# A change to a kernel

A Trainium2 kernel in Tile for eight cores. Each change is traced through the code before it is run; then its result is given, and at the end why.

## The inputs

From the reference program:

~~~python
kernel_name = 'mk_xattn_seq_d1_seqx_r4_59430a'
~~~

The reference program's inputs, by name, type and shape, before any split over the cores:

~~~text
x: bfloat16 [32, 128, 512]
ctx_2048: bfloat16 [32, 128, 512]
mask_1x1xSxS2_fc1: bfloat16 [1, 1, 128, 128]
mask_Bx1xSxS2_ff1: bfloat16 [32, 1, 128, 128]
L0_xattn_ln1_s: bfloat16 [512]
L0_xattn_ln1_b: bfloat16 [512]
L0_xattn_w_qkv: bfloat16 [512, 1536]
L0_xattn_b_qkv: bfloat16 [1536]
L0_xattn_w_ao: bfloat16 [512, 512]
L0_xattn_b_ao: bfloat16 [512]
L0_xattn_ln2_s: bfloat16 [512]
L0_xattn_ln2_b: bfloat16 [512]
L0_xattn_w_q: bfloat16 [512, 512]
L0_xattn_b_q: bfloat16 [512]
L0_xattn_w_kv: bfloat16 [512, 1024]
L0_xattn_b_kv: bfloat16 [1024]
L0_xattn_w_co: bfloat16 [512, 512]
L0_xattn_b_co: bfloat16 [512]
L0_xattn_ln3_s: bfloat16 [512]
L0_xattn_ln3_b: bfloat16 [512]
L0_xattn_w1: bfloat16 [512, 2048]
L0_xattn_b1: bfloat16 [2048]
L0_xattn_w2: bfloat16 [2048, 512]
L0_xattn_b2: bfloat16 [512]
~~~

## The kernel

This version passes the check below.

~~~python
import concourse.bass as bass
import concourse.tile as tile
from concourse import mybir
from concourse.masks import make_identity
from concourse.replica_groups import get_dma_mask_from_physical, logical_to_physical_core_id
F32 = mybir.dt.float32
BF = mybir.dt.bfloat16
A = mybir.AluOpType
AF = mybir.ActivationFunctionType
P = 128
H = 512
NH = 16
HD = 32
NB = 4
C4 = 4
EPS = 1e-5
SHIFT = 10000.0
INV = 1.0 / (HD ** 0.5)
_SH = ("core_a", "core_b", "hbm")
def input_shard_spec():
    return {
        "x": (_SH, None, None),
        "ctx_2048": (_SH, None, None),
        "mask_Bx1xSxS2_ff1": (_SH, None, None, None),
    }
ROWS = [[("L0_xattn_ln1_s", 4), ("L0_xattn_ln1_b", 4), ("L0_xattn_b_qkv", 12)],
        [("L0_xattn_ln2_s", 4), ("L0_xattn_ln2_b", 4), ("L0_xattn_ln3_s", 4), ("L0_xattn_ln3_b", 4), ("L0_xattn_b_q", 4),
         ("L0_xattn_b_kv", 8), ("L0_xattn_b1", 16)]]
class _Buf:
    def __init__(self, tag, bufs, make):
        self.tag, self.bufs, self.make = tag, bufs, make
        self.users, self.tile, self.given = [], None, False
class _Op:
    __slots__ = ("eng", "cost", "fn", "deps", "allocs", "prio", "start", "end", "left", "succ", "lat")
class _Plan:
    def __init__(self):
        self.ops, self.last_w, self.readers = [], {}, {}
        self.prio = 0
    def add(self, eng, cost, fn, rd=(), wr=(), after=(), lat=0.0):
        op = _Op()
        op.eng, op.cost, op.fn, op.prio, op.start, op.lat = eng, cost, fn, (self.prio, len(self.ops)), None, lat
        deps, op.allocs = set(after), []
        for k in (*rd, *wr):
            b = k[0] if isinstance(k, tuple) and isinstance(k[0], _Buf) else k
            if isinstance(b, _Buf):
                if b not in op.allocs:
                    op.allocs.append(b)
                    b.users.append(op)
        for k in rd:
            deps.update(self.last_w.get(k, ()))
            self.readers.setdefault(k, []).append(op)
        for k in wr:
            deps.update(self.last_w.get(k, ()))
            deps.update(self.readers.pop(k, ()))
            self.last_w[k] = [op]
        deps.discard(op)
        op.deps = deps
        self.ops.append(op)
        return op
    def emit(self):
        free, given, order = {}, {}, []
        dma_free = 0.0
        for op in self.ops:
            op.succ = []
        for op in self.ops:
            op.left = len(op.deps)
            for d in op.deps:
                d.succ.append(op)
        ready = [op for op in self.ops if not op.left]
        while ready:
            best = {}
            for op in ready:
                t = free.get(op.eng, 0.0)
                blocked = False
                for d in op.deps:
                    t = max(t, d.end if d.eng == op.eng else d.end + 0.2)
                for b in op.allocs:
                    if b.given:
                        continue
                    if b.tag == "mm" and any(d.start is None for u in b.users for d in u.deps if d not in b.users):
                        blocked = True
                        break
                    g = given.get(b.tag, [])
                    if len(g) >= b.bufs:
                        for u in g[-b.bufs].users:
                            if u.start is None:
                                blocked = True
                                break
                            t = max(t, u.end + (0.0 if u.eng == op.eng else 0.2))
                    if blocked:
                        break
                if blocked:
                    continue
                best.setdefault(op.eng, []).append((t, op))
            if not best:
                def nm(o): return f"{o.prio[0]}.{o.eng}.{o.cost:.2f}"
                L=[]
                for op in ready:
                    for b in op.allocs:
                        g=given.get(b.tag,[])
                        if not b.given and len(g)>=b.bufs:
                            L.append(nm(op)+" wants "+b.tag+" held until "+str([nm(u)+"("+",".join(nm(d) for d in u.deps if d.start is None)+")" for u in g[-b.bufs].users if u.start is None]))
                raise AssertionError("\n".join(L))
            assert best
            pick = None
            for eng, cand in best.items():
                t0 = max(min(t for t, _ in cand), free.get(eng, 0.0))
                t, op = min(((t, op) for t, op in cand if t <= t0 + 0.03), key=lambda c: c[1].prio)
                if pick is None or t < pick[0]:
                    pick = (t, op)
            t, op = pick
            op.start = t
            free[op.eng] = t + op.cost
            op.end = t + op.cost
            if op.lat:
                dma_free = max(dma_free, t + 1.0) + op.lat
                op.end = dma_free + 0.9
            for b in op.allocs:
                if not b.given:
                    b.given = True
                    given.setdefault(b.tag, []).append(b)
            order.append(op)
            ready.remove(op)
            for n in op.succ:
                n.left -= 1
                if not n.left:
                    ready.append(n)
        assert len(order) == len(self.ops)
        order.sort(key=lambda o: o.start)
        import collections
        bz=collections.Counter()
        for o in order: bz[o.eng]+=o.cost
        print("PLAN end", max(o.end for o in order), dict(bz))
        st=collections.OrderedDict()
        for o in order: st.setdefault(o.prio[0],[]).append(o)
        for p in sorted(st): print(p, "%.1f-%.1f"%(st[p][0].start,max(o.end for o in st[p])), end="; ")
        print()
        for op in order:
            for b in op.allocs:
                b.tile = b.tile or b.make()
            op.fn()
def kernel(tc, ins, outs):
    nc = tc.nc
    x_d, e_d = ins["x"], ins["ctx_2048"]
    W = {k[len("L0_xattn_"):]: v for k, v in ins.items() if k.startswith("L0_xattn_")}
    out_d = outs[0]
    import contextlib
    with contextlib.ExitStack() as es:
        const = es.enter_context(tc.tile_pool(name="const", bufs=1))
        work = es.enter_context(tc.tile_pool(name="work", bufs=2))
        psS = es.enter_context(tc.tile_pool(name="psS", bufs=1, space=bass.MemoryType.PSUM))
        psM = es.enter_context(tc.tile_pool(name="psM", bufs=4, space=bass.MemoryType.PSUM))
        plan = _Plan()
        add = plan.add
        COL = 0.55e-3
        def buf(tag, shape, dtype, bufs):
            return _Buf(tag, bufs, lambda: work.tile(shape, dtype, name=tag, bufs=bufs))
        def mm(shape=(P, H), dtype=F32):
            return _Buf("mm", 4, lambda: psM.tile(list(shape), dtype, name="mm"))
        ident = const.tile([P, P], BF, name="ident")
        mhalf = const.tile([P, 1], F32, name="mhalf")
        hund = const.tile([P, H], BF, name="hund")
        sv1 = [const.tile([P, NH, HD + 1], BF, name=f"sv{b}") for b in range(NB)]
        cv1 = [const.tile([P, NH, HD + 1], BF, name=f"cv{b}") for b in range(NB)]
        add("Pool", 0.6, lambda: make_identity(nc, ident[:]), wr=["ident"])
        add("Pool", 0.1, lambda: nc.gpsimd.memset(mhalf[:], -0.5), wr=["mhalf"])
        add("DVE", 0.6, lambda: nc.vector.memset(hund[:], 100.0), wr=["hund"])
        def ones():
            for t in (*sv1, *cv1):
                nc.vector.memset(t[:, :, HD:HD + 1], 1.0)
        add("DVE", 0.2, ones, wr=["ones"])
        def warm():
            wps = psS.tile([P, H], F32, name="S0")
            for i in range(9):
                nc.tensor.matmul(wps[:], lhsT=hund[:, 0:P], rhs=hund[:], start=True, stop=True)
        add("PE", 4.0, warm, rd=["hund"])
        xt = const.tile([P, NB, H], BF, name="xt")
        enc = const.tile([P, NB, H], BF, name="enc")
        encT = const.tile([P, C4, NB, P], BF, name="encT")
        off = {}
        vrows = []
        for k, rows in enumerate(ROWS):
            n_rows = sum(n for _, n in rows)
            vrows.append((const.tile([n_rows, P], BF, name=f"vrow{k}"), const.tile([P, n_rows], F32, name=f"vcol{k}"), n_rows))
            r = 0
            for name, n in rows:
                off[name[len("L0_xattn_"):]] = (k, r)
                r += n
        def col(name, i, n=1):
            k, o = off[name]
            return vrows[k][1][:, o + i:o + i + n]
        def row_load(k, name, n, q):
            r = off[name[len("L0_xattn_"):]][1]
            q.dma_start(out=vrows[k][0][r:r + n, :], in_=ins[name].rearrange("(n p) -> n p", p=P))
        def load(mb, fn, key, eng="SP", cost=0.4, after=()):
            add(eng, cost, fn, wr=[key], lat=mb * 3.15, after=after)
        late = []
        def x_load(b):
            load(0.125, lambda: nc.sync.dma_start(out=xt[:, b, :], in_=x_d[b]), ("x", b))
        x_load(0)
        for name, n in ROWS[0]:
            load(0.01, lambda name=name, n=n: row_load(0, name, n, nc.scalar), name, "ACT")
        w_t = {}
        def w_load(key, name, lo, c0, c1, kc, n):
            t = w_t.get(key)
            if t is None:
                t = w_t[key] = const.tile([P, kc, n], BF, name="w_" + key)
            src = W[name].rearrange("(c p) n -> p c n", p=P)
            return t, src
        def w_piece(key, name, lo=0, after=()):
            t, src = w_load(key, name, lo, 0, C4, C4, H)
            load(0.5, lambda: nc.sync.dma_start(out=t[:], in_=src[:, :, lo:lo + H]), key, after=after)
        def w1_piece(i, after=()):
            t, src = w_load("w1", "w1", 0, 0, C4, C4, 4 * H)
            load(0.5, lambda: nc.sync.dma_start(out=t[:, :, i * H:(i + 1) * H], in_=src[:, :, i * H:(i + 1) * H]), ("w1", i), after=after)
        def w2_piece(i, after=()):
            t, src = w_load("w2", "w2", 0, 0, C4, 16, H)
            load(0.5, lambda: nc.sync.dma_start(out=t[:, 4 * i:4 * i + 4, :], in_=src[:, 4 * i:4 * i + 4, :]), ("w2", i), after=after)
        load(0.5, lambda: nc.sync.dma_start(out=enc[:], in_=e_d[:].rearrange("b p f -> p b f")), "enc")
        w_piece("ck", "w_kv", 0)
        w_piece("sq", "w_qkv", 0)
        w_piece("sk", "w_qkv", H)
        x_load(1)
        w_piece("sv", "w_qkv", 2 * H)
        x_load(2)
        x_load(3)
        w_piece("cv", "w_kv", H)
        w_piece("ao", "w_ao")
        mself = const.tile([P, P], BF, name="mself")
        mcross = const.tile([P, NB, P], BF, name="mcross")
        bcast = {}
        def bcast_load(name):
            t = bcast[name] = const.tile([P, H], BF, name=name + "_bc")
            load(0.12, lambda: nc.gpsimd.dma_start(out=t[:], in_=W[name][:].unsqueeze(0).to_broadcast([P, H])), name + "_bc", "Pool", 0.6)
        bq = {n: const.tile([P, 4], F32, name=n + "_s") for n in ("b_qkv", "b_q")}
        def vec_table(k, bname):
            vrow, vcol, n_rows = vrows[k]
            t = mm((P, n_rows), BF)
            add("PE", 0.1, lambda: nc.tensor.transpose(t.tile[:], vrow[:], ident[0:n_rows, 0:n_rows]),
                rd=["ident"] + [name for name, _ in ROWS[k]], wr=[t])
            def fin():
                nc.vector.tensor_copy(vcol[:], t.tile[:])
                nc.vector.tensor_single_scalar(out=bq[bname][:], in_=col(bname, 0, 4), scalar=INV, op=A.mult)
            add("DVE", 0.3, fin, rd=[t], wr=[f"vcol{k}"])
        def layernorm_T(src, src_key, names, vk, dst, dst_key):
            mv, st, rs = buf("mv", [P, 2], F32, 4), buf("st", [P, 6], F32, 4), buf("rs", [P, 1], F32, 4)
            xn = buf("xn", [P, H], BF, 2)
            def stats():
                nc.vector.bn_stats(st.tile[:], src())
                nc.vector.bn_aggr(mv.tile[:], st.tile[:])
            add("DVE", 0.75, stats, rd=[src_key], wr=[st, mv])
            def rstd():
                nc.gpsimd.tensor_scalar(out=rs.tile[:], in0=mv.tile[:, 1:2], scalar1=EPS, scalar2=1.0, op0=A.add, op1=A.mult)
                nc.gpsimd.tensor_tensor(out=rs.tile[:], in0=rs.tile[:], in1=mhalf[:], op=A.pow)
            add("Pool", 0.75, rstd, rd=[mv, "mhalf"], wr=[rs])
            add("DVE", 0.33, lambda: nc.vector.tensor_scalar(out=xn.tile[:], in0=src(), scalar1=mv.tile[:, 0:1], scalar2=rs.tile[:],
                                                             op0=A.subtract, op1=A.mult), rd=[src_key, mv, rs], wr=[xn])
            pt = mm((P, C4, P), BF)
            def tr():
                for c in range(C4):
                    nc.tensor.transpose(pt.tile[:, c, :], xn.tile[:, c * P:(c + 1) * P], ident[:])
            add("PE", 4 * P * COL, tr, rd=[xn, "ident"], wr=[pt])
            def g_dve():
                for c in (0, 2):
                    nc.vector.tensor_scalar(out=dst(c), in0=pt.tile[:, c, :], scalar1=col(names[0], c), scalar2=col(names[1], c),
                                            op0=A.mult, op1=A.add)
            def g_act():
                for c in (1, 3):
                    nc.scalar.activation(out=dst(c), in_=pt.tile[:, c, :], func=AF.Identity, bias=col(names[1], c), scale=col(names[0], c))
            add("DVE", 0.4, g_dve, rd=[pt, vk], wr=[dst_key + (0,)])
            add("ACT", 0.55, g_act, rd=[pt, vk], wr=[dst_key + (1,)])
        def proj_T(out, w, w_key, lhs, lhs_keys, evac):
            ps = mm((P, C4, P))
            def mms():
                for j in range(4):
                    for c in range(C4):
                        nc.tensor.matmul(ps.tile[:, j, :], lhsT=w_t[w][:, c, j * P:(j + 1) * P], rhs=lhs(c), start=(c == 0), stop=(c == C4 - 1))
            add("PE", 16 * P * COL, mms, rd=[w, *lhs_keys], wr=[ps])
            if evac[0] == "q":
                def ev():
                    nc.vector.scalar_tensor_tensor(out=out.tile[:], in0=ps.tile[:], scalar=INV,
                                                   in1=bq[evac[1]][:].unsqueeze(2).to_broadcast([P, C4, P]), op0=A.mult, op1=A.add)
                add("DVE", 0.65, ev, rd=[ps, evac[2]], wr=[out])
            else:
                def ev():
                    for j in range(4):
                        nc.scalar.activation(out=out.tile[:, j, :], in_=ps.tile[:, j, :], func=AF.Identity, bias=col(evac[1], 4 + j), scale=1.0)
                add("ACT", 1.0, ev, rd=[ps, evac[2]], wr=[out])
        def proj_V(dst, dst_key, w, lhs, lhs_keys, eng):
            ps = mm()
            def mms():
                for c in range(C4):
                    nc.tensor.matmul(ps.tile[:], lhsT=lhs(c), rhs=w_t[w][:, c, :], start=(c == 0), stop=(c == C4 - 1))
            add("PE", 4 * H * COL, mms, rd=[w, *lhs_keys], wr=[ps])
            def ev():
                src = ps.tile[:].rearrange("p (h d) -> p h d", d=HD)
                if eng == "ACT":
                    nc.scalar.copy(dst[:, :, 0:HD], src)
                else:
                    nc.vector.tensor_copy(dst[:, :, 0:HD], src)
            add(eng, 0.55, ev, rd=[ps, "ones"], wr=[dst_key])
        def fold_bias(dst, dst_key, bname, lo, w, b, vk):
            bvb = buf("bvb", [P, C4, P], BF, 1)
            add("DVE", 0.35, lambda: nc.vector.tensor_copy(bvb.tile[:], col(bname, lo, C4).unsqueeze(2).to_broadcast([P, C4, P])),
                rd=[vk], wr=[bvb])
            ps = mm()
            def mms():
                for c in range(C4):
                    nc.tensor.matmul(ps.tile[:], lhsT=bvb.tile[:, c, :], rhs=w_t[w][:, c, :], start=(c == 0), stop=(c == C4 - 1))
            add("PE", 4 * H * COL, mms, rd=[bvb, w], wr=[ps])
            add("DVE", 0.6, lambda: nc.vector.tensor_tensor(out=dst[:], in0=ps.tile[:], in1=bcast[b][:], op=A.add), rd=[ps, b + "_bc"], wr=[dst_key])
        def attention(qT, q_key, kT, k_key, v1, v_key, mask, mask_key, w, dst, resid, exp_after=()):
            exps = []
            S = [_Buf(f"S{g}", 1, lambda g=g: psS.tile([P, 4, P], F32, name=f"S{g}")) for g in range(4)]
            def scores():
                for g in range(4):
                    nc.tensor.matmul(S[g].tile[:].rearrange("p c k -> p (c k)"), lhsT=hund[32 * g:32 * g + 1, 0:P], rhs=hund[32 * g:32 * g + 1, :],
                                     start=True, stop=False, tile_position=(32 * g, 0), skip_group_check=True)
                for c in range(4):
                    for g in range(4):
                        nc.tensor.matmul(S[g].tile[:, c, :], lhsT=qT(g, c), rhs=kT(g, c), start=False, stop=(c == 3),
                                         tile_position=(32 * g, 0), skip_group_check=True)
            add("PE", 0.8, scores, rd=["hund", q_key, k_key], wr=S)
            nm, mx = buf("nm", [P, 16], F32, 2), buf("mx", [P, 16], F32, 2)
            Pt, PT = buf("Pt", [P, 4, 4, P], BF, 2), buf("PT", [P, 4, 4, P], BF, 2)
            for g in range(4):
                T = buf("T", [P, 4, P], F32, 4)
                def masked(g=g, T=T):
                    for c in range(4):
                        hh = 4 * g + c
                        nc.vector.tensor_tensor_reduce(out=T.tile[:, c, :], in0=S[g].tile[:, c, :], in1=mask, op0=A.mult, op1=A.max,
                                                       scale=1.0, scalar=-3e38, accum_out=mx.tile[:, hh:hh + 1])
                    if g % 2 == 1:
                        nc.vector.tensor_single_scalar(out=nm.tile[:, 4 * g:4 * g + 4], in_=mx.tile[:, 4 * g:4 * g + 4], scalar=-1.0, op=A.mult)
                add("DVE", 0.85 + 0.08 * (g % 2), masked, rd=[S[g], mask_key], wr=[T, (mx, g), (nm, g)])
                if g % 2 == 0:
                    add("Pool", 1.0, lambda g=g, T=T: nc.gpsimd.tensor_tensor(
                        out=T.tile[:], in0=T.tile[:], in1=mx.tile[:, 4 * g:4 * g + 4].unsqueeze(2).to_broadcast([P, 4, P]), op=A.subtract),
                        rd=[(mx, g)], wr=[T])
                    e = add("ACT", 0.53, lambda g=g, T=T: nc.scalar.activation(out=Pt.tile[:, g], in_=T.tile[:], func=AF.Exp, scale=1.0),
                            rd=[T], wr=[(Pt, g)], after=exp_after)
                else:
                    def ex(g=g, T=T):
                        for c in range(4):
                            hh = 4 * g + c
                            nc.scalar.activation(out=Pt.tile[:, g, c, :], in_=T.tile[:, c, :], func=AF.Exp, bias=nm.tile[:, hh:hh + 1], scale=1.0)
                    e = add("ACT", 1.18, ex, rd=[T, (nm, g)], wr=[(Pt, g)], after=exp_after)
                exps.append(e)
                if g % 2 == 1:
                    tr = add("SP", 1.15, lambda g=g: nc.sync.dma_start_transpose(PT.tile[:, g - 1:g + 1].rearrange("p g c q -> p (g c) q"),
                                                                           Pt.tile[:, g - 1:g + 1].rearrange("p g c q -> p (g c q)")),
                        rd=[(Pt, g - 1), (Pt, g)], wr=[(PT, g // 2)], lat=0.9)
                    if late:
                        late.pop(0)([tr])
            ctx = buf("ctx", [P, H], BF, 2)
            for gp in range(2):
                o, rec = mm((P, 8, HD + 1)), buf("rec", [P, 8], F32, 4)
                def pv(gp=gp, o=o):
                    for i in range(8):
                        g, c = 2 * gp + i // 4, i % 4
                        nc.tensor.matmul(o.tile[:, i, :], lhsT=PT.tile[:, g, c, :], rhs=v1[:, 4 * c + g, :], start=True, stop=True)
                add("PE", 0.4, pv, rd=[(PT, gp), v_key], wr=[o])
                def norm(gp=gp, o=o, rec=rec):
                    ctx_v = ctx.tile[:].rearrange("p (c g d) -> p g c d", c=4, g=4)
                    nc.vector.reciprocal(rec.tile[:], o.tile[:, :, HD])
                    nc.vector.tensor_tensor(out=ctx_v[:, 2 * gp:2 * gp + 2], in0=o.tile[:, :, 0:HD].rearrange("p (g c) d -> p g c d", g=2),
                                            in1=rec.tile[:].rearrange("p (g c) -> p g c", g=2).unsqueeze(3).to_broadcast([P, 2, 4, HD]), op=A.mult)
                add("DVE", 0.5, norm, rd=[o], wr=[(ctx, gp), rec])
            pt, ctxT = mm((P, C4, P), BF), buf("ctxT", [P, C4, P], BF, 2)
            def tr():
                for c in range(C4):
                    nc.tensor.transpose(pt.tile[:, c, :], ctx.tile[:, c * P:(c + 1) * P], ident[:])
            add("PE", 4 * P * COL, tr, rd=[(ctx, 0), (ctx, 1), "ident"], wr=[pt])
            add("ACT", 0.5, lambda: nc.scalar.copy(ctxT.tile[:], pt.tile[:]), rd=[pt], wr=[ctxT])
            ps = mm()
            def mms():
                for c in range(C4):
                    nc.tensor.matmul(ps.tile[:], lhsT=ctxT.tile[:, c, :], rhs=w_t[w][:, c, :], start=(c == 0), stop=(c == C4 - 1))
            add("PE", 4 * H * COL, mms, rd=[ctxT, w], wr=[ps])
            add("DVE", 0.62, lambda: nc.vector.tensor_tensor(out=dst.tile[:], in0=ps.tile[:], in1=resid.tile[:], op=A.add), rd=[ps, resid], wr=[dst])
            return exps
        ckT = const.tile([P, C4, NB, P], BF, name="ckT")
        mine = const.tile([P, NB, H], BF, name="mine")
        bias_ao = const.tile([P, H], F32, name="bias_ao")
        bias_co = const.tile([P, H], F32, name="bias_co")
        qT, kT, xb, x1, q2, x2, lnT3, xb3 = ({} for _ in range(8))
        def enc_T(b):
            pt = mm((P, C4, P), BF)
            def tr():
                for c in range(C4):
                    nc.tensor.transpose(pt.tile[:, c, :], enc[:, b, c * P:(c + 1) * P], ident[:])
            add("PE", 0.45, tr, rd=["enc", "ident"], wr=[pt])
            if b % 2:
                add("ACT", 0.5, lambda: nc.scalar.copy(encT[:, :, b, :], pt.tile[:]), rd=[pt], wr=[("encT", b)])
            else:
                add("DVE", 0.4, lambda: nc.vector.tensor_copy(encT[:, :, b, :], pt.tile[:]), rd=[pt], wr=[("encT", b)])
        def enc_k(j):
            ps = mm()
            def mms():
                for c in range(C4):
                    nc.tensor.matmul(ps.tile[:], lhsT=w_t["ck"][:, c, j * P:(j + 1) * P], rhs=encT[:, c].rearrange("p b t -> p (b t)"),
                                     start=(c == 0), stop=(c == C4 - 1))
            add("PE", 4 * H * COL, mms, rd=["ck"] + [("encT", b) for b in range(NB)], wr=[ps])
            add("ACT", 0.58, lambda: nc.scalar.activation(out=ckT[:, j].rearrange("p b t -> p (b t)"), in_=ps.tile[:], func=AF.Identity,
                                                          bias=col("b_kv", j), scale=1.0), rd=[ps, "vcol1"], wr=[("ckT", j)])
        def enc_v(b):
            proj_V(cv1[b], ("cv1", b), "cv", lambda c: encT[:, c, b, :], [("encT", b)], "DVE")
        def a(b):
            lnT = buf("lnT", [P, C4, P], BF, 3)
            layernorm_T(lambda: xt[:, b, :], ("x", b), ("ln1_s", "ln1_b"), "vcol0", lambda c: lnT.tile[:, c, :], (lnT,))
            keys = [(lnT, 0), (lnT, 1)]
            qT[b], kT[b] = buf("qT", [P, C4, P], BF, 3), buf("kT", [P, C4, P], BF, 3)
            proj_T(qT[b], "sq", None, lambda c: lnT.tile[:, c, :], keys, ("q", "b_qkv", "vcol0"))
            proj_T(kT[b], "sk", None, lambda c: lnT.tile[:, c, :], keys, ("k", "b_qkv", "vcol0"))
            proj_V(sv1[b], ("sv1", b), "sv", lambda c: lnT.tile[:, c, :], keys, "ACT")
        def b_(b):
            xb[b] = buf("xb", [P, H], F32, 4)
            x1[b] = buf("x1", [P, H], F32, 5)
            add("Pool", 1.1, lambda: nc.gpsimd.tensor_tensor(out=xb[b].tile[:], in0=xt[:, b, :], in1=bias_ao[:], op=A.add),
                rd=[("x", b), "bias_ao"], wr=[xb[b]])
            sl = lambda t, g, c: t.tile[32 * g:32 * g + 32, c, :]
            return attention(lambda g, c: sl(qT[b], g, c), qT[b], lambda g, c: sl(kT[b], g, c), kT[b], sv1[b], ("sv1", b),
                             mself[:], "mself", "ao", x1[b], xb[b])
        def cpre(b):
            lnT = buf("lnT", [P, C4, P], BF, 3)
            layernorm_T(lambda: x1[b].tile[:], x1[b], ("ln2_s", "ln2_b"), "vcol1", lambda c: lnT.tile[:, c, :], (lnT,))
            q2[b] = buf("qT", [P, C4, P], BF, 3)
            proj_T(q2[b], "q", None, lambda c: lnT.tile[:, c, :], [(lnT, 0), (lnT, 1)], ("q", "b_q", "vcol1"))
        def c_(b, exp_after=()):
            r = buf("xb", [P, H], F32, 4)
            x2[b] = buf("x1", [P, H], F32, 5)
            add("Pool", 1.1, lambda: nc.gpsimd.tensor_tensor(out=r.tile[:], in0=x1[b].tile[:], in1=bias_co[:], op=A.add),
                rd=[x1[b], "bias_co"], wr=[r])
            k_keys = [("ckT", j) for j in range(4)]
            e = attention(lambda g, c: q2[b].tile[32 * g:32 * g + 32, c, :], q2[b], lambda g, c: ckT[32 * g:32 * g + 32, c, b, :], k_keys[-1],
                          cv1[b], ("cv1", b), mcross[:, b, :], "mcross", "co", x2[b], r, exp_after)
            return e
        def dpre(b):
            hf, i = b // 2, b % 2
            if i == 0:
                lnT3[hf] = buf("lnT3", [P, C4, 2, P], BF, 2)
            layernorm_T(lambda: x2[b].tile[:], x2[b], ("ln3_s", "ln3_b"), "vcol1", lambda c: lnT3[hf].tile[:, c, i, :], (lnT3[hf], i))
            xb3[b] = buf("xb", [P, H], F32, 4)
            add("Pool", 1.1, lambda: nc.gpsimd.tensor_tensor(out=xb3[b].tile[:], in0=x2[b].tile[:], in1=bcast["b2"][:], op=A.add),
                rd=[x2[b], "b2_bc"], wr=[xb3[b]])
        hT = {}
        def mlp1(hf, gelu_after):
            hT[hf] = buf("hT", [P, 16, 2, P], BF, 1)
            gelus = []
            for jj in range(8):
                ps = mm((P, 2, 2 * P))
                def mms(ps=ps, jj=jj):
                    for k in range(2):
                        j = 2 * jj + k
                        for c in range(C4):
                            nc.tensor.matmul(ps.tile[:, k, :], lhsT=w_t["w1"][:, c, j * P:(j + 1) * P],
                                             rhs=lnT3[hf].tile[:, c].rearrange("p b t -> p (b t)"), start=(c == 0), stop=(c == C4 - 1))
                add("PE", 4 * H * COL, mms, rd=[("w1", jj // 2)] + [(lnT3[hf], i, k) for i in range(2) for k in range(2)], wr=[ps])
                def gl(ps=ps, jj=jj):
                    for k in range(2):
                        j = 2 * jj + k
                        nc.scalar.activation(out=hT[hf].tile[:, j].rearrange("p b t -> p (b t)"), in_=ps.tile[:, k, :], func=AF.Gelu_apprx_tanh,
                                             bias=col("b1", j), scale=1.0)
                gelus.append(add("ACT", 0.75, gl, rd=[ps, "vcol1"], wr=[(hT[hf], jj)], after=gelu_after))
            return gelus
        def mlp2(b):
            hf, i = b // 2, b % 2
            ps = mm()
            for q in range(4):
                def mms(q=q):
                    for c in range(4 * q, 4 * q + 4):
                        nc.tensor.matmul(ps.tile[:], lhsT=hT[hf].tile[:, c, i, :], rhs=w_t["w2"][:, c, :], start=(c == 0), stop=(c == 15))
                add("PE", 4 * H * COL, mms, rd=[("w2", q), (hT[hf], 2 * q), (hT[hf], 2 * q + 1)], wr=[ps])
            add("DVE", 0.62, lambda: nc.vector.tensor_tensor(out=mine[:, b, :], in0=ps.tile[:], in1=xb3[b].tile[:], op=A.add),
                rd=[ps, xb3[b]], wr=[("mine", b)])
        def stage(p, f, *args):
            plan.prio = p
            return f(*args)
        stage(0, vec_table, 0, "b_qkv")
        stage(1, a, 0)
        load(0.05, lambda: nc.gpsimd.dma_start(out=mself[:], in_=ins["mask_1x1xSxS2_fc1"][0, 0]), "mself", "Pool", 0.6)
        for name, n in ROWS[1]:
            load(0.01, lambda name=name, n=n: row_load(1, name, n, nc.gpsimd), name, "Pool", 0.55)
        bcast_load("b_ao")
        for b in range(NB):
            stage(2, enc_T, b)
        stage(2, vec_table, 1, "b_q")
        w_load("q", "w_q", 0, 0, C4, C4, H)
        w_load("co", "w_co", 0, 0, C4, C4, H)
        w_load("w1", "w1", 0, 0, C4, C4, 4 * H)
        w_load("w2", "w2", 0, 0, C4, 16, H)
        late.append(lambda t: w_piece("q", "w_q", 0, t))
        late.append(lambda t: w_piece("co", "w_co", 0, t))
        for i in range(4):
            late.append(lambda t, i=i: w1_piece(i, t))
        for i in range(4):
            late.append(lambda t, i=i: w2_piece(i, t))
        load(0.12, lambda: nc.gpsimd.dma_start(out=mcross[:], in_=ins["mask_Bx1xSxS2_ff1"].rearrange("b o q k -> q (b o) k")), "mcross", "Pool", 0.8)
        bcast_load("b_co")
        bcast_load("b2")
        stage(5, fold_bias, bias_ao, "bias_ao", "b_qkv", 8, "ao", "b_ao", "vcol0")
        stage(4, b_, 0)
        stage(6, a, 1)
        for j in range(4):
            stage(11, enc_k, j)
        stage(7, b_, 1)
        stage(8, a, 2)
        stage(9, b_, 2)
        stage(12, enc_v, 0)
        stage(12, fold_bias, bias_co, "bias_co", "b_kv", 4, "co", "b_co", "vcol1")
        stage(13, cpre, 0)
        ex = stage(14, c_, 0)
        stage(15, enc_v, 1)
        stage(15, cpre, 1)
        ex += stage(16, c_, 1)
        stage(17, a, 3)
        ex += stage(18, b_, 3)
        stage(19, enc_v, 2)
        stage(19, cpre, 2)
        ex += stage(20, c_, 2)
        stage(21, dpre, 0)
        stage(22, dpre, 1)
        stage(23, enc_v, 3)
        stage(23, cpre, 3)
        gel = stage(24, mlp1, 0, ex)
        ex = stage(25, c_, 3, gel)
        stage(26, mlp2, 0)
        stage(26, mlp2, 1)
        stage(27, dpre, 2)
        stage(27, dpre, 3)
        stage(28, mlp1, 1, ex)
        stage(29, mlp2, 2)
        stage(29, mlp2, 3)
        with tc.manual_schedule():
            plan.emit()
        every = const.tile([P, 7, NB * H], BF, name="every")
        with tc.collective(replica_groups=[list(range(8))], shared_outs=[every[:]], sems=4) as cc:
            for arm in tc.SwitchCoreId([mybir.EngineType.Pool, mybir.EngineType.SP], n=128):
                me = arm.logical % 8
                root_phys = logical_to_physical_core_id(arm.logical - me)
                masks = {}
                for r in range(1, 8):
                    masks[r] = get_dma_mask_from_physical(logical_to_physical_core_id(arm.logical - me + r), root_phys)
                if me == 0:
                    cc.wait_entry_barrier(synchronizes=[every[:]])
                    for b in range(NB):
                        cc.wait_inc(cc.sems[b], sum(bin(m).count("1") for m in masks.values()), acquire=[every[:, :, b * H:(b + 1) * H]])
                    for b in range(NB):
                        nc.sync.dma_start(out=out_d[b], in_=mine[:, b, :])
                        nc.sync.dma_start(out=out_d[4 + b:32:4].rearrange("r p f -> p r f"), in_=every[:, :, b * H:(b + 1) * H])
                else:
                    for b in range(NB):
                        cc.remote_dma(every[:, me - 1, b * H:(b + 1) * H], mine[:, b, :], remote_sem=cc.sems[b],
                                      pid=root_phys % 8, routing_id=arm.pa.rid, dma_engine_mask=masks[me])
~~~

## The check

Each version is built for the chip and then run in the instruction-level simulator with its race detector on. The run must end, and the outputs must be finite and agree with the reference within bounds. A version can fail by a data race, a semaphore race, a deadlock, NaN or inf, wrong values, a read of memory that it has not written, or a refusal by the build. The simulator fills memory that was never written with NaN and refuses most reads of bytes that still belong to an earlier tile. Tile gives a tile its slot at its first write; tiles of one tag take their slots in the order in which the code first writes them, while other ready work may be reordered; a deadlock over slots is found when the kernel is built.

## Change 1, to the kernel above

~~~diff
--- before.py
+++ after.py
@@ -16,6 +16,7 @@
 EPS = 1e-5
 SHIFT = 10000.0
 INV = 1.0 / (HD ** 0.5)
+SEQ = [("b", 0), ("b", 1), ("c", 0), ("b", 2), ("c", 1), ("d", (0,)), ("b", 3), ("c", 2), ("d", (1,)), ("c", 3), ("d", (2,)), ("d", (3,))]
 _SH = ("core_a", "core_b", "hbm")
 def input_shard_spec():
     return {
@@ -57,7 +58,24 @@
         op.deps = deps
         self.ops.append(op)
         return op
+    def rank(self):
+        waiting = {op: 0 for op in self.ops}
+        for op in self.ops:
+            for d in op.deps:
+                waiting[d] += 1
+        level = {op: 0.0 for op in self.ops}
+        todo = [op for op in self.ops if not waiting[op]]
+        while todo:
+            op = todo.pop()
+            level[op] += op.cost + (op.lat + 1.9 if op.lat else 0.0)
+            op.prio = (-level[op], op.prio[1])
+            for d in op.deps:
+                level[d] = max(level[d], level[op] + (0.2 if d.eng != op.eng else 0.0))
+                waiting[d] -= 1
+                if not waiting[d]:
+                    todo.append(d)
     def emit(self):
+        self.rank()
         free, given, order = {}, {}, []
         dma_free = 0.0
         for op in self.ops:
@@ -92,16 +110,7 @@
                 if blocked:
                     continue
                 best.setdefault(op.eng, []).append((t, op))
-            if not best:
-                def nm(o): return f"{o.prio[0]}.{o.eng}.{o.cost:.2f}"
-                L=[]
-                for op in ready:
-                    for b in op.allocs:
-                        g=given.get(b.tag,[])
-                        if not b.given and len(g)>=b.bufs:
-                            L.append(nm(op)+" wants "+b.tag+" held until "+str([nm(u)+"("+",".join(nm(d) for d in u.deps if d.start is None)+")" for u in g[-b.bufs].users if u.start is None]))
-                raise AssertionError("\n".join(L))
-            assert best
+            assert best, "no operation can run"
             pick = None
             for eng, cand in best.items():
                 t0 = max(min(t for t, _ in cand), free.get(eng, 0.0))
@@ -127,14 +136,6 @@
                     ready.append(n)
         assert len(order) == len(self.ops)
         order.sort(key=lambda o: o.start)
-        import collections
-        bz=collections.Counter()
-        for o in order: bz[o.eng]+=o.cost
-        print("PLAN end", max(o.end for o in order), dict(bz))
-        st=collections.OrderedDict()
-        for o in order: st.setdefault(o.prio[0],[]).append(o)
-        for p in sorted(st): print(p, "%.1f-%.1f"%(st[p][0].start,max(o.end for o in st[p])), end="; ")
-        print()
         for op in order:
             for b in op.allocs:
                 b.tile = b.tile or b.make()
@@ -309,8 +310,9 @@
                     nc.tensor.matmul(ps.tile[:], lhsT=bvb.tile[:, c, :], rhs=w_t[w][:, c, :], start=(c == 0), stop=(c == C4 - 1))
             add("PE", 4 * H * COL, mms, rd=[bvb, w], wr=[ps])
             add("DVE", 0.6, lambda: nc.vector.tensor_tensor(out=dst[:], in0=ps.tile[:], in1=bcast[b][:], op=A.add), rd=[ps, b + "_bc"], wr=[dst_key])
-        def attention(qT, q_key, kT, k_key, v1, v_key, mask, mask_key, w, dst, resid, exp_after=()):
-            exps = []
+        table = {"exp": [], "gelu": [], "scores": []}
+        def attention(qT, q_key, kT, k_key, v1, v_key, mask, mask_key, w, dst, resid):
+            exp_after = table["gelu"]
             S = [_Buf(f"S{g}", 1, lambda g=g: psS.tile([P, 4, P], F32, name=f"S{g}")) for g in range(4)]
             def scores():
                 for g in range(4):
@@ -320,7 +322,7 @@
                     for g in range(4):
                         nc.tensor.matmul(S[g].tile[:, c, :], lhsT=qT(g, c), rhs=kT(g, c), start=False, stop=(c == 3),
                                          tile_position=(32 * g, 0), skip_group_check=True)
-            add("PE", 0.8, scores, rd=["hund", q_key, k_key], wr=S)
+            table["scores"] = [add("PE", 0.8, scores, rd=["hund", q_key, k_key], wr=S, after=table["scores"])]
             nm, mx = buf("nm", [P, 16], F32, 2), buf("mx", [P, 16], F32, 2)
             Pt, PT = buf("Pt", [P, 4, 4, P], BF, 2), buf("PT", [P, 4, 4, P], BF, 2)
             for g in range(4):
@@ -345,7 +347,7 @@
                             hh = 4 * g + c
                             nc.scalar.activation(out=Pt.tile[:, g, c, :], in_=T.tile[:, c, :], func=AF.Exp, bias=nm.tile[:, hh:hh + 1], scale=1.0)
                     e = add("ACT", 1.18, ex, rd=[T, (nm, g)], wr=[(Pt, g)], after=exp_after)
-                exps.append(e)
+                table["exp"].append(e)
                 if g % 2 == 1:
                     tr = add("SP", 1.15, lambda g=g: nc.sync.dma_start_transpose(PT.tile[:, g - 1:g + 1].rearrange("p g c q -> p (g c) q"),
                                                                            Pt.tile[:, g - 1:g + 1].rearrange("p g c q -> p (g c q)")),
@@ -378,7 +380,6 @@
                     nc.tensor.matmul(ps.tile[:], lhsT=ctxT.tile[:, c, :], rhs=w_t[w][:, c, :], start=(c == 0), stop=(c == C4 - 1))
             add("PE", 4 * H * COL, mms, rd=[ctxT, w], wr=[ps])
             add("DVE", 0.62, lambda: nc.vector.tensor_tensor(out=dst.tile[:], in0=ps.tile[:], in1=resid.tile[:], op=A.add), rd=[ps, resid], wr=[dst])
-            return exps
         ckT = const.tile([P, C4, NB, P], BF, name="ckT")
         mine = const.tile([P, NB, H], BF, name="mine")
         bias_ao = const.tile([P, H], F32, name="bias_ao")
@@ -419,60 +420,62 @@
             add("Pool", 1.1, lambda: nc.gpsimd.tensor_tensor(out=xb[b].tile[:], in0=xt[:, b, :], in1=bias_ao[:], op=A.add),
                 rd=[("x", b), "bias_ao"], wr=[xb[b]])
             sl = lambda t, g, c: t.tile[32 * g:32 * g + 32, c, :]
-            return attention(lambda g, c: sl(qT[b], g, c), qT[b], lambda g, c: sl(kT[b], g, c), kT[b], sv1[b], ("sv1", b),
+            attention(lambda g, c: sl(qT[b], g, c), qT[b], lambda g, c: sl(kT[b], g, c), kT[b], sv1[b], ("sv1", b),
                              mself[:], "mself", "ao", x1[b], xb[b])
         def cpre(b):
             lnT = buf("lnT", [P, C4, P], BF, 3)
             layernorm_T(lambda: x1[b].tile[:], x1[b], ("ln2_s", "ln2_b"), "vcol1", lambda c: lnT.tile[:, c, :], (lnT,))
             q2[b] = buf("qT", [P, C4, P], BF, 3)
             proj_T(q2[b], "q", None, lambda c: lnT.tile[:, c, :], [(lnT, 0), (lnT, 1)], ("q", "b_q", "vcol1"))
-        def c_(b, exp_after=()):
+        def c_(b):
             r = buf("xb", [P, H], F32, 4)
             x2[b] = buf("x1", [P, H], F32, 5)
             add("Pool", 1.1, lambda: nc.gpsimd.tensor_tensor(out=r.tile[:], in0=x1[b].tile[:], in1=bias_co[:], op=A.add),
                 rd=[x1[b], "bias_co"], wr=[r])
             k_keys = [("ckT", j) for j in range(4)]
-            e = attention(lambda g, c: q2[b].tile[32 * g:32 * g + 32, c, :], q2[b], lambda g, c: ckT[32 * g:32 * g + 32, c, b, :], k_keys[-1],
-                          cv1[b], ("cv1", b), mcross[:, b, :], "mcross", "co", x2[b], r, exp_after)
-            return e
-        def dpre(b):
-            hf, i = b // 2, b % 2
-            if i == 0:
-                lnT3[hf] = buf("lnT3", [P, C4, 2, P], BF, 2)
-            layernorm_T(lambda: x2[b].tile[:], x2[b], ("ln3_s", "ln3_b"), "vcol1", lambda c: lnT3[hf].tile[:, c, i, :], (lnT3[hf], i))
-            xb3[b] = buf("xb", [P, H], F32, 4)
-            add("Pool", 1.1, lambda: nc.gpsimd.tensor_tensor(out=xb3[b].tile[:], in0=x2[b].tile[:], in1=bcast["b2"][:], op=A.add),
-                rd=[x2[b], "b2_bc"], wr=[xb3[b]])
+            attention(lambda g, c: q2[b].tile[32 * g:32 * g + 32, c, :], q2[b], lambda g, c: ckT[32 * g:32 * g + 32, c, b, :], k_keys[-1],
+                          cv1[b], ("cv1", b), mcross[:, b, :], "mcross", "co", x2[b], r)
+        def dpre(g):
+            n = len(g)
+            lnT3[g] = buf(f"lnT3_{n}", [P, C4, n, P], BF, 2)
+            for i, b in enumerate(g):
+                layernorm_T(lambda b=b: x2[b].tile[:], x2[b], ("ln3_s", "ln3_b"), "vcol1", lambda c, i=i: lnT3[g].tile[:, c, i, :], (lnT3[g], i))
+                xb3[b] = buf("xb", [P, H], F32, 4)
+                add("Pool", 1.1, lambda b=b: nc.gpsimd.tensor_tensor(out=xb3[b].tile[:], in0=x2[b].tile[:], in1=bcast["b2"][:], op=A.add),
+                    rd=[x2[b], "b2_bc"], wr=[xb3[b]])
         hT = {}
-        def mlp1(hf, gelu_after):
-            hT[hf] = buf("hT", [P, 16, 2, P], BF, 1)
+        def mlp1(g):
+            n = len(g)
+            per = 4 // n
+            hT[g] = buf(f"hT_{n}", [P, 16, n * P], BF, 1 if n == 2 else 2)
             gelus = []
-            for jj in range(8):
-                ps = mm((P, 2, 2 * P))
+            for jj in range(16 // per):
+                ps = mm((P, per, n * P))
                 def mms(ps=ps, jj=jj):
-                    for k in range(2):
-                        j = 2 * jj + k
+                    for k in range(per):
+                        j = per * jj + k
                         for c in range(C4):
                             nc.tensor.matmul(ps.tile[:, k, :], lhsT=w_t["w1"][:, c, j * P:(j + 1) * P],
-                                             rhs=lnT3[hf].tile[:, c].rearrange("p b t -> p (b t)"), start=(c == 0), stop=(c == C4 - 1))
-                add("PE", 4 * H * COL, mms, rd=[("w1", jj // 2)] + [(lnT3[hf], i, k) for i in range(2) for k in range(2)], wr=[ps])
+                                             rhs=lnT3[g].tile[:, c].rearrange("p b t -> p (b t)"), start=(c == 0), stop=(c == C4 - 1))
+                add("PE", 4 * H * COL, mms, rd=[("w1", per * jj // 4)] + [(lnT3[g], i, k) for i in range(n) for k in range(2)], wr=[ps])
                 def gl(ps=ps, jj=jj):
-                    for k in range(2):
-                        j = 2 * jj + k
-                        nc.scalar.activation(out=hT[hf].tile[:, j].rearrange("p b t -> p (b t)"), in_=ps.tile[:, k, :], func=AF.Gelu_apprx_tanh,
-                                             bias=col("b1", j), scale=1.0)
-                gelus.append(add("ACT", 0.75, gl, rd=[ps, "vcol1"], wr=[(hT[hf], jj)], after=gelu_after))
-            return gelus
-        def mlp2(b):
-            hf, i = b // 2, b % 2
-            ps = mm()
-            for q in range(4):
-                def mms(q=q):
-                    for c in range(4 * q, 4 * q + 4):
-                        nc.tensor.matmul(ps.tile[:], lhsT=hT[hf].tile[:, c, i, :], rhs=w_t["w2"][:, c, :], start=(c == 0), stop=(c == 15))
-                add("PE", 4 * H * COL, mms, rd=[("w2", q), (hT[hf], 2 * q), (hT[hf], 2 * q + 1)], wr=[ps])
-            add("DVE", 0.62, lambda: nc.vector.tensor_tensor(out=mine[:, b, :], in0=ps.tile[:], in1=xb3[b].tile[:], op=A.add),
-                rd=[ps, xb3[b]], wr=[("mine", b)])
+                    for k in range(per):
+                        j = per * jj + k
+                        nc.scalar.activation(out=hT[g].tile[:, j, :], in_=ps.tile[:, k, :], func=AF.Gelu_apprx_tanh, bias=col("b1", j), scale=1.0)
+                gelus.append(add("ACT", per * (0.15 + 0.1 * n) + (1.3 if jj == 0 else 0), gl, rd=[ps, "vcol1"],
+                                 wr=[(hT[g], per * jj + k) for k in range(per)], after=table["exp"]))
+            table["gelu"] = table["gelu"] + gelus if not table["exp"] else gelus
+            table["exp"] = []
+        def mlp2(g):
+            for i, b in enumerate(g):
+                ps = mm()
+                for q in range(4):
+                    def mms(q=q, ps=ps, i=i):
+                        for c in range(4 * q, 4 * q + 4):
+                            nc.tensor.matmul(ps.tile[:], lhsT=hT[g].tile[:, c, i * P:(i + 1) * P], rhs=w_t["w2"][:, c, :], start=(c == 0), stop=(c == 15))
+                    add("PE", 4 * H * COL, mms, rd=[("w2", q)] + [(hT[g], 4 * q + k) for k in range(4)], wr=[ps])
+                add("DVE", 0.62, lambda b=b, ps=ps: nc.vector.tensor_tensor(out=mine[:, b, :], in0=ps.tile[:], in1=xb3[b].tile[:], op=A.add),
+                    rd=[ps, xb3[b]], wr=[("mine", b)])
         def stage(p, f, *args):
             plan.prio = p
             return f(*args)
@@ -498,39 +501,26 @@
         load(0.12, lambda: nc.gpsimd.dma_start(out=mcross[:], in_=ins["mask_Bx1xSxS2_ff1"].rearrange("b o q k -> q (b o) k")), "mcross", "Pool", 0.8)
         bcast_load("b_co")
         bcast_load("b2")
-        stage(5, fold_bias, bias_ao, "bias_ao", "b_qkv", 8, "ao", "b_ao", "vcol0")
-        stage(4, b_, 0)
-        stage(6, a, 1)
-        for j in range(4):
-            stage(11, enc_k, j)
-        stage(7, b_, 1)
-        stage(8, a, 2)
-        stage(9, b_, 2)
-        stage(12, enc_v, 0)
-        stage(12, fold_bias, bias_co, "bias_co", "b_kv", 4, "co", "b_co", "vcol1")
-        stage(13, cpre, 0)
-        ex = stage(14, c_, 0)
-        stage(15, enc_v, 1)
-        stage(15, cpre, 1)
-        ex += stage(16, c_, 1)
-        stage(17, a, 3)
-        ex += stage(18, b_, 3)
-        stage(19, enc_v, 2)
-        stage(19, cpre, 2)
-        ex += stage(20, c_, 2)
-        stage(21, dpre, 0)
-        stage(22, dpre, 1)
-        stage(23, enc_v, 3)
-        stage(23, cpre, 3)
-        gel = stage(24, mlp1, 0, ex)
-        ex = stage(25, c_, 3, gel)
-        stage(26, mlp2, 0)
-        stage(26, mlp2, 1)
-        stage(27, dpre, 2)
-        stage(27, dpre, 3)
-        stage(28, mlp1, 1, ex)
-        stage(29, mlp2, 2)
-        stage(29, mlp2, 3)
+        fold_bias(bias_ao, "bias_ao", "b_qkv", 8, "ao", "b_ao", "vcol0")
+        crossed = False
+        for name, arg in SEQ:
+            if name == "b":
+                if arg:
+                    a(arg)
+                b_(arg)
+            elif name == "c":
+                if not crossed:
+                    crossed = True
+                    for j in range(4):
+                        enc_k(j)
+                    fold_bias(bias_co, "bias_co", "b_kv", 4, "co", "b_co", "vcol1")
+                enc_v(arg)
+                cpre(arg)
+                c_(arg)
+            else:
+                dpre(arg)
+                mlp1(arg)
+                mlp2(arg)
         with tc.manual_schedule():
             plan.emit()
         every = const.tile([P, 7, NB * H], BF, name="every")
~~~

### Trace

1. The diff, in order.
- `SEQ`: a new order of self-attention (b), cross-attention (c) and MLP (d) per batch.
- `rank()`: overwrites `op.prio` with (-longest path to the end, index).
- `emit`: calls `rank`; the diagnostic text and prints go.
- `attention`: `table` holds exps, gelus and the last scores op. Scores ops are chained. Tags S0..S3, T, Pt and PT are unchanged.
- `dpre`, `mlp1`, `mlp2`: work on a tuple `g`. Tags become `lnT3_1` (2 slots) and `hT_1` (2 slots); mm shape is (P, 4, 128).
- The stage list becomes a loop over `SEQ`.

2. Do weight loads enter the plan before their readers? `late.pop(0)([tr])` runs twice per attention. b0 takes q and co, b1 takes w1 0 and 1, c0 takes w1 2 and 3, b2 takes w2 0 and 1, c1 takes w2 2 and 3. The first c follows b1, so `fold_bias` on "co" and `cpre` on "q" find `last_w` entries. d(0,) follows c1, so all w1 and w2 keys exist. The three later attentions find `late` empty. Closed by `if late:`.

3. MLP indices with n = 1, per = 4. `16 // per` gives 4 trips.
- jj = 0: j = 0..3, columns 0..511, key ("w1", 0).
- jj = 2: j = 8..11, columns 1024..1535, key ("w1", 2).
- jj = 3: j = 12..15, columns 1536..2047, key ("w1", 3).

`ps` is 4 x 128 fp32 = 2048 bytes, one bank. Four sequential groups each start in that bank after the preceding group ends. A clear of written-bits, per the Trainium skill's PSUM page, leaves the data, so a finished group survives. mlp2 with q = 3 reads hT chunks 12..15 under keys (hT, 12)..(hT, 15), written by jj = 3. The lambdas bind `b`, `i` and `ps` as defaults. Operands and engines stay as they were.

4. Space: `hT_1` is 16 x 128 x 2 = 4096 bytes times 2 slots, the former 8192. `lnT3_1` is 1024 x 2 instead of 2048 x 2. SBUF does not grow, and psM and psS keep four banks each.

5. Do exp and gelu lists form a cycle? mlp1(0,) takes the 20 exps of b0, b1, c0, b2, c1. b3 and c2 wait for its 4 gelus; mlp1(1,) waits for their 8 exps; c3 waits for those gelus; mlp1(2,) waits for c3. mlp1(3,) gets an empty list, but its input needs c3's x2. All edges point to earlier ops, so `rank` reaches every op.

6. Can the planner run out of slots, which would hit `assert best`? The scores chain fixes the S order, and b3 cannot take S before c1's masked ops start, so T is requested in attention order.
- qT: likely order q0, q1, q2, q3, c0, c1, c2, c3 with three slots. q3 waits for scores b0, c0 for scores b1, c1 for scores b2, c2 for scores b3. Scores b2 needs only c0, and scores b3 needs c1, already given. No cycle. An order with q3 ahead of q2 would give c1 the slot of q3 and lock, but x2 is loaded ahead of x3 and its path is longer.
- xb, four slots: xb0..xb3, r0, r1, r2, then r3 and the MLP residuals. The eighth waits for b3's residual add, which needs gelus d0, not any mlp2 result. No cycle.
- x1, five slots: the sixth needs x1[0], whose readers come early.
- mm: the rule for tag "mm" defers a slot until every user's outside deps have started, but not until the evacuation has its destination slot. q3 and k3 may hold two banks until scores b0, which needs no mm. For d(2,), four mm tiles could wait on `hT_1` while mlp2(0,) wants one; but d2's gelus need c3's exps, and mlp2(0,) is ready well before those.

7. Does the plan know every producer? `c_` passes `k_keys[-1]`, only ("ckT", 3), while `kT(g, c)` reads `ckT[..., c, b, :]` for c = 0..3. So enc_k 0, 1 and 2 have no successor in the plan. Before, stage numbers ran them in j order. Now `rank` gives them level about 1.1 + 0.2 + 0.58 = 1.9, among the lowest of all PE and ACT ops, while enc_k(3) inherits the level of scores c0. If any of the three is emitted after scores c0, the matmul reads ckT columns never written.

8. How late can they fall? The list scheduler idles no engine when an op is ready, so they need one gap. With 0.5 MB at 1.575 us, the ranked loads place x0, sq, sk, sv, x1 and ao before enc and ck, which arrive near 13 us; enc_T ends near 16. Scores b0 starts near 10; its transposes queue behind the loads to about 17. Then pv, norm, transpose, output matmul, residual, LN and the q projection put scores c0 near 25. From 16 to 25 PE holds enc_k(3), parts of a(2) and a(3), enc_v, b0 and b1's tail: about 8 to 10 us, with waits on DVE between them. The three need 3.3 us on PE and 1.74 us on ACT, whose exps for b1 take 3.4 us. Gaps are likely, but no printed edge enforces the order; four mm slots held for DVE evacuations could delay them.

9. Does the low level of `warm` matter? It writes S0 without a plan buffer, but becomes ready near 0.8 us when PE has nothing else, and finishes before scores b0.

10. Weighing: the indices, lists and slots hold. The riskiest access is scores c0 reading ckT 0..2, covered only by the idle time between enc_T and the long b0-to-c0 chain, not by a plan key. The estimate places those writes first. The forecast is a pass with a real chance of an unwritten read there, and a smaller chance of slots locking.

Verdict before the run: it passes the check (chance of passing: 57 in 100).

### Result

The version read memory that it had not written, or went out of bounds.

~~~text
concourse.bass_interp.WorkerFailure: Worker process crashed during simulation: 1 (exit code 1), 2 (exit code 1), 3 (exit code 1), 4 (exit code 1), 5 (exit code 1), 6 (exit code 1), 7 (exit code 1), 8 (exit code 1)
Worker 1 raised RuntimeError: Attempt to read data for sbuf tensor ckT_134 (id: 34) accessed memory that's uninitialized
(The other workers' errors are in this exception's `raised`, and on stderr.)
~~~

## Trying a fix

Step 7 found this fault: the message's uninitialized read of `ckT_134`, reported by worker 1, is cross-attention's `kT(g, c)` meeting `k_keys[-1]`. The repair must make every scores operation depend on all the keys it reads, so `attention` takes a list of keys.

~~~diff
--- before.py
+++ after.py
@@ -323,5 +323,5 @@
                         nc.tensor.matmul(S[g].tile[:, c, :], lhsT=qT(g, c), rhs=kT(g, c), start=False, stop=(c == 3),
                                          tile_position=(32 * g, 0), skip_group_check=True)
-            table["scores"] = [add("PE", 0.8, scores, rd=["hund", q_key, k_key], wr=S, after=table["scores"])]
+            table["scores"] = [add("PE", 0.8, scores, rd=["hund", q_key, *k_key], wr=S, after=table["scores"])]
             nm, mx = buf("nm", [P, 16], F32, 2), buf("mx", [P, 16], F32, 2)
             Pt, PT = buf("Pt", [P, 4, 4, P], BF, 2), buf("PT", [P, 4, 4, P], BF, 2)
@@ -421,5 +421,5 @@
                 rd=[("x", b), "bias_ao"], wr=[xb[b]])
             sl = lambda t, g, c: t.tile[32 * g:32 * g + 32, c, :]
-            attention(lambda g, c: sl(qT[b], g, c), qT[b], lambda g, c: sl(kT[b], g, c), kT[b], sv1[b], ("sv1", b),
+            attention(lambda g, c: sl(qT[b], g, c), qT[b], lambda g, c: sl(kT[b], g, c), [kT[b]], sv1[b], ("sv1", b),
                              mself[:], "mself", "ao", x1[b], xb[b])
         def cpre(b):
@@ -434,5 +434,5 @@
                 rd=[x1[b], "bias_co"], wr=[r])
             k_keys = [("ckT", j) for j in range(4)]
-            attention(lambda g, c: q2[b].tile[32 * g:32 * g + 32, c, :], q2[b], lambda g, c: ckT[32 * g:32 * g + 32, c, b, :], k_keys[-1],
+            attention(lambda g, c: q2[b].tile[32 * g:32 * g + 32, c, :], q2[b], lambda g, c: ckT[32 * g:32 * g + 32, c, b, :], k_keys,
                           cv1[b], ("cv1", b), mcross[:, b, :], "mcross", "co", x2[b], r)
         def dpre(g):
~~~

All four `enc_k` evacuations now precede the first cross-attention scores, and `rank` gives each of them that path's level. No tile is added. The other keys printed cover their readers. The new risk is a different emission order: earlier `enc_k` banks of tag "mm" could shift the order of "qT" or "xb" and lock slots. The projections need no scores result, so a lock looks unlikely. Chance of passing: 82 in 100.

The patched version passed the check.

The pass confirms that complete keys remove the unwritten read without a slot lock. It does not show which chunk came late, and the patched version was not run on a chip. The patch cures the fault: each added edge is a real read, and nothing of the change is given up. "The projections need no scores result" holds for `enc_k`, but `cpre` projects from `x1[b]`, which self-attention's scores feed.

## Why change 1 failed

The rule is the planner code's: `emit` makes an operation wait only for its declared keys, its `after` list and its slots, and Tile cannot make a read wait for a write traced after it. Before the change all four `enc_k` shared stage 11, where the tie went to the lower index, so waiting for j = 3 also covered 0..2. A chip would be harmed: by this order the matmul would take leftover SBUF bytes as keys (not run).

The trace in hindsight. Step 7 found the missing edges: "So enc_k 0, 1 and 2 have no successor in the plan." Step 8 then went wrong with "Gaps are likely", and step 10 let idle time stand in for an edge.

Its times (enc and ck arriving near 13 us, enc_T ending near 16, scores c0 near 25) are estimates: the step uses 1.575 us for 0.5 MB, but shows neither the levels that rank the loads nor a run of the DMA clock `dma_free = max(dma_free, t + 1.0) + op.lat`. Its PE load was guessed at "about 8 to 10 us" of a 9 us window. By that count hardly any room was left for three PE operations of 1.126 us (3.38 us in all, where the step wrote 3.3).

Step 8's "so they need one gap" was also false: in the printed code each `enc_k` is a separate PE operation that needs its own opening and an "mm" slot, while scores take S banks and no mm slot, so scores can overtake. Comparing the levels within the plan pointed to the danger, though levels alone do not settle the order.

Step 6 settled slots on guessed orders; the build did get through, since the simulator ran. The slot lock it feared did not occur in the patched version either.

To carry over. When a change replaces hand-set priorities in such a planner, compare every operation's declared read keys with the slices its function reads. A missing key that issue order used to cover becomes a fault when the new order emits the reader before the write, and an estimate of idle time does not rule that out.
